# A change to a kernel

A Trainium2 kernel in raw Bass. Each change is traced through the code before it is run; then its result is given, and at the end why.

## The inputs

From the reference program:

~~~python
kernel_name = 'mk_macaron_d1_jaxref_r8_000ea0'
~~~

The reference program's inputs, by name, type and shape:

~~~text
L0_attn_x: float32 [4, 1024, 256]
L0_attn_Wq: float32 [256, 256]
L0_attn_bq: float32 [256]
L0_attn_Wk: float32 [256, 256]
L0_attn_bk: float32 [256]
L0_attn_Wv: float32 [256, 256]
L0_attn_bv: float32 [256]
L0_attn_Wo: float32 [256, 256]
L0_attn_bo: float32 [256]
L0_ffn_W1: float32 [1024, 256]
L0_ffn_W2: float32 [256, 1024]
L0_ffn_W3: float32 [1024, 256]
~~~

## The kernel

This version passes the check below. Parts that the changes do not touch are left out, as marked.

~~~python
from contextlib import ExitStack
import numpy as np
import concourse.bass as bass
from concourse import mybir
F32 = mybir.dt.float32
F32R = mybir.dt.float32r
I32 = mybir.dt.int32
ALU = mybir.AluOpType
ACT = mybir.ActivationFunctionType
AX = mybir.AxisListType
P = 128
B, S, D = 4, 1024, 256
HID = 1024
NH = 16
DH = D // NH
TOK = B * S
CH = 512
NC = TOK // CH
TPC = CH // P
KD = D // P
NHT = HID // P
EPS = 1e-5
QUADS = B * NH // 4
NB = S // P
NEG = -1e38
SCALE = float(DH) ** -0.5
def later(value):
    return not isinstance(value, int) or value > 0
def build_program(nc, x, w1t, w3t, w2t, wqkvo, bqk, bvo, cos_t, sin_t, hadamard, identity, causal, out):
    with ExitStack() as ctx:
        def sb(name, shape, dt=F32, scope=ctx):
            return scope.enter_context(nc.sbuf_tensor(name, shape, dt))
        def sem(name):
            return ctx.enter_context(nc.semaphore(name))
        dve_passed, pool_passed = sem("dve_passed"), sem("pool_passed")
        qk_d = nc.dram_tensor("qk_scratch", [2, 2, NC, D, CH], F32, kind="Internal").ap()
# ... lines 37 to 47 left out
        ps = ctx.enter_context(nc.psum_tensor("ps", [P, 8, CH], F32))
        GATE, LIN, YB, TB = (0, 1), (2, 3), 4, 6
# ... lines 50 to 54 left out
        with ExitStack() as scope:
# ... lines 56 to 62 left out
            with nc.Block() as block:
                @block.sync
                def _(sp):
# ... lines 66 to 75 left out
                def _(act):
# ... lines 77 to 83 left out
                    act.activation(w2_h[:], ps[:, 0:4, :].rearrange("p b (c d) -> p (b c) d", d=D), ACT.Identity,
                                   scale=0.5 / 32.0).then_inc(w2_h_ready, 1)
                @block.vector
                def _(dve):
# ... lines 88 to 97 left out
                    for n, (low, high, raw) in enumerate(((w1_l, w1_h, w1_raw), (w3_l, w3_h, w3_raw), (wp_l, wp_h, wp_raw))):
                        dve.wait_ge(high_ready, n + 1)
                        dve.tensor_tensor(low[:], raw[:], high[:].bitcast(F32), ALU.subtract).then_inc(low_ready, 1)
                    dve.wait_ge(w2_h_ready, 1)
                    dve.scalar_tensor_tensor(w2_l[:].rearrange("p c d -> p (c d)"),
                                             ps[:, 0:4, :].rearrange("p b n -> p (b n)"), 0.5 / 32.0,
                                             w2_h[:].bitcast(F32).rearrange("p c d -> p (c d)"),
                                             ALU.mult, ALU.subtract).then_inc(w2_l_ready, 1)
                @block.tensor
                def _(pe):
                    pe.wait_ge(had_ready, 1)
                    pe.wait_ge(w2x_ready, 1)
                    for c in range(NHT):
                        dst = ps[:, c // 2, (c % 2) * D:(c % 2 + 1) * D]
                        pe.matmul(dst, had[:], w2x_h[:, c, :], start=True, stop=False)
                        pe.matmul(dst, had[:], w2x_l[:, c, :], start=False, stop=True).then_inc(w2_ps_ready, 1)
        xin_loaded, xres_ready = sem("xin_loaded"), sem("xres_ready")
        stats_ready, var_ready, rstd_ready, xn_ready = sem("stats_ready"), sem("var_ready"), sem("rstd_ready"), sem("xn_ready")
        seed_ready, newton_step = sem("seed_ready"), sem("newton_step")
        xT_ready, xh_ready, xl_ready = sem("xT_ready"), sem("xh_ready"), sem("xl_ready")
        gate_ready, lin_ready, silu_ready, hid_ready = sem("gate_ready"), sem("lin_ready"), sem("silu_ready"), sem("hid_ready")
        hh_ready, hl_ready, y_ready, xo_ready, xo_stored = (
            sem("hh_ready"), sem("hl_ready"), sem("y_ready"), sem("xo_ready"), sem("xo_stored"))
# ... lines 121 to 140 left out
        def ln_stats(dve, src, f, n, stats_done, var_done, seed_done):
            for j in range(TPC):
                dve.bn_stats(f.stats[:, j, :], src[:, j, :]).then_inc(stats_done, 1)
# ... lines 144 to 170 left out
        def ln_scale(dve, dst, src, f, n, rstd_done, done):
            dve.wait_ge(rstd_done, n + 1)
            for j in range(TPC):
                ins = dve.tensor_scalar(dst[:, j, :], src[:, j, :], f.mv[:, j, 0:1], f.rstd[:, j:j + 1],
                                        ALU.subtract, ALU.mult)
            ins.then_inc(done, 1)
        def pe_transpose(pe, src, done):
            for k in range(KD):
                for j in range(TPC):
                    ins = pe.transpose(ps[:, TB + k, j * P:(j + 1) * P], src[:, j, k * P:(k + 1) * P], ident[:])
                ins.then_inc(done, 1)
        def pe_up(pe, f, n, hts, banks_free=None):
            for ht in hts:
                g, r = n * NHT + ht, ht % 2
                if ht == 0:
                    pe.wait_ge(xh_ready, KD * n + KD)
                    pe.wait_ge(xl_ready, KD * n + KD)
                    if banks_free is not None and later(banks_free[1]):
                        pe.wait_ge(*banks_free)
                for w_h, w_l, bank, freed, done in ((w1_h, w1_l, GATE[r], silu_ready, gate_ready),
                                                    (w3_h, w3_l, LIN[r], hid_ready, lin_ready)):
                    if later(g - 1):
                        pe.wait_ge(freed, g - 1)
                    cols = slice(ht * P, (ht + 1) * P)
                    for k in range(KD):
                        pe.matmul(ps[:, bank, :], w_h[:, k, cols], f.xh[:, k, :], start=(k == 0), stop=False)
                        pe.matmul(ps[:, bank, :], w_h[:, k, cols], f.xl[:, k, :], start=False, stop=False)
                        ins = pe.matmul(ps[:, bank, :], w_l[:, k, cols], f.xh[:, k, :], start=False, stop=(k == KD - 1))
                    ins.then_inc(done, 1)
        def pe_down(pe, f, n, tiles):
            for j in tiles:
                dst = ps[:, YB + j // 2, (j % 2) * D:(j % 2 + 1) * D]
                if j % 2 == 0 and later(2 * n - 1 + j // 2):
                    pe.wait_ge(xo_ready, 2 * n - 1 + j // 2)
                for ht in range(NHT):
                    if j == 0:
                        pe.wait_ge(hh_ready, NHT * n + ht + 1)
                        pe.wait_ge(hl_ready, NHT * n + ht + 1)
                    cols = slice(j * P, (j + 1) * P)
                    pe.matmul(dst, f.hh[:, ht, cols], w2_h[:, ht, :], start=(ht == 0), stop=False)
                    pe.matmul(dst, f.hh[:, ht, cols], w2_l[:, ht, :], start=False, stop=False)
                    ins = pe.matmul(dst, f.hl[:, ht, cols], w2_h[:, ht, :], start=False, stop=(ht == NHT - 1))
                ins.then_inc(y_ready, 1)
        def act_x_high(act, dst, n, transposed, done):
            for k in range(KD):
                act.wait_ge(transposed, KD * n + k + 1)
                act.activation(dst[:, k, :], ps[:, TB + k, :], ACT.Identity).then_inc(done, 1)
        def act_silu(act, f, n, ht):
# ... lines 219 to 222 left out
            act.activation(f.silu[:, r, :], ps[:, GATE[r], :], ACT.Silu).then_inc(silu_ready, 1)
        def act_hidden_high(act, f, n, ht):
# ... lines 225 to 228 left out
            act.activation(f.hh[:, ht, :], f.hid[:, r, :], ACT.Identity).then_inc(hh_ready, 1)
        def act_up(act, f, n, hts):
            for ht in hts:
                act_silu(act, f, n, ht)
                if ht:
                    act_hidden_high(act, f, n, ht - 1)
            if hts[-1] == NHT - 1:
                act_hidden_high(act, f, n, NHT - 1)
# ... lines 237 to 241 left out
        def dve_hidden(dve, f, n, hts):
            for ht in hts:
                g, r = n * NHT + ht, ht % 2
                dve.wait_ge(silu_ready, g + 1)
                dve.wait_ge(lin_ready, g + 1)
                if later(g - 1):
                    dve.wait_ge(hl_ready, g - 1)
                dve.tensor_tensor(f.hid[:, r, :], ps[:, LIN[r], :], f.silu[:, r, :], ALU.mult).then_inc(hid_ready, 1)
# ... lines 250 to 262 left out
        def pool_hidden_low(pool, f, n, hts):
            for ht in hts:
                g, r = n * NHT + ht, ht % 2
                pool.wait_ge(hh_ready, g + 1)
                pool.tensor_tensor(f.hl[:, ht, :], f.hid[:, r, :], f.hh[:, ht, :].bitcast(F32), ALU.subtract)\
                    .then_inc(hl_ready, 1)
        def rows(dram, c):
            return dram[bass.ts(c, CH), :].rearrange("(j p) d -> p j d", p=P)
        mid_stats, mid_var, mid_rstd, x1n_ready = sem("mid_stats"), sem("mid_var"), sem("mid_rstd"), sem("x1n_ready")
        mid_seed, mid_newton = sem("mid_seed"), sem("mid_newton")
        x1T_ready, x1h_ready, x1l_ready = sem("x1T_ready"), sem("x1h_ready"), sem("x1l_ready")
        proj_ready, qb_ready, v_ready, v_kept, v_stored = (
            sem("proj_ready"), sem("qb_ready"), sem("v_ready"), sem("v_kept"), sem("v_stored"))
# ... lines 276 to 283 stand in the diff
        with ExitStack() as scope:
            f = ffn_buffers(scope, 1)
# ... lines 286 to 293 left out
            cos_s, sin_s = sb("cos_s", [P, CH], F32, scope), sb("sin_s", [P, CH], F32, scope)
            qb = sb("qb", [P, 2, CH], F32, scope)
# ... lines 296 to 302 stand in the diff
                def _(sp):
                    def load_x(c):
                        if later(c):
                            sp.wait_ge(xres_ready, c)
                            sp.wait_ge(xn_ready, c)
                        sp.dma_start(f.xin[:], rows(x, c)).then_inc(xin_loaded, 16)
                    def load_tables(c):
                        if later(NPJ * c):
                            sp.wait_ge(rope_ready, NPJ * c)
                        sp.dma_start(cos_s[:], cos_t[:, bass.ts(c % 2, CH)]).then_inc(table_loaded, 16)
# ... lines 313 to 326 stand in the diff
                        sp.wait_ge(xo_ready, 2 * c + 2)
                        sp.dma_start(rows(x1_d, c), f.xo[:]).then_inc(xo_stored, 16)
                    load_x(0)
                    load_x(1)
# ... lines 331 to 337 left out
                    with sp.Fori(2, NC - 1) as c:
                        steady(c)
                    load_tables(NC - 2)
                    store_projections(NC - 2)
# ... lines 342 to 350 stand in the diff
                def _(pe):
                    def transpose_x(c):
                        pe.wait_ge(xn_ready, c + 1)
                        if later(TPC * (c - 1)):
# ... lines 355 to 359 left out
                    def project(c, silu_before, hid_before):
                        pe.wait_ge(x1h_ready, KD * c + KD)
                        pe.wait_ge(x1l_ready, KD * c + KD)
                        for j in range(NPJ):
                            which, e = j // KD, j % KD
                            bank, cols = PIECE_BANK[j], slice(e * P, (e + 1) * P)
# ... lines 366 to 369 left out
                            for k in range(KD):
                                pe.matmul(ps[:, bank, :], wp_h[:, which, k, cols], x1h[:, k, :], start=(k == 0), stop=False)
                                pe.matmul(ps[:, bank, :], wp_h[:, which, k, cols], x1l[:, k, :], start=False, stop=False)
                                ins = pe.matmul(ps[:, bank, :], wp_l[:, which, k, cols], x1h[:, k, :],
                                                start=False, stop=(k == KD - 1))
                            ins.then_inc(proj_ready, 1)
                        for j in range(TPC):
                            dst, cols = ps[:, TB + j // 2, (j % 2) * D:(j % 2 + 1) * D], slice(j * P, (j + 1) * P)
                            for k in range(KD):
                                pe.matmul(dst, x1h[:, k, cols], wp_h[:, 2, k, :], start=(k == 0), stop=False)
                                pe.matmul(dst, x1h[:, k, cols], wp_l[:, 2, k, :], start=False, stop=False)
                                ins = pe.matmul(dst, x1l[:, k, cols], wp_h[:, 2, k, :], start=False, stop=(k == KD - 1))
                            ins.then_inc(v_ready, 1)
# ... lines 383 to 405 left out
                    pe.wait_ge(qb_ready, NPJ * (NC - 1))
                    project(NC - 1, NHT * NC, NHT * NC)
                @block.scalar
                def _(act):
                    def biased(c, j):
                        m, r = NPJ * c + j, j % 2
                        act.wait_ge(proj_ready, m + 1)
                        if later(m - 1):
                            act.wait_ge(swap_ready, m - 1)
                            act.wait_ge(cos_ready, m - 1)
                        act.activation(qb[:, r, :], ps[:, PIECE_BANK[j], :], ACT.Identity,
                                       bias=bqk_s[:, j // KD, j % KD:j % KD + 1]).then_inc(qb_ready, 1)
# ... lines 418 to 426 stand in the diff
                            biased(c, j)
                            rope_high(c, j - 1)
                        rope_high(c, NPJ - 1)
# ... lines 430 to 446 left out
                def _(dve):
# ... lines 448 to 450 left out
                    def scale_in(c):
                        if later(KD * c):
                            dve.wait_ge(xT_ready, KD * c)
                        ln_scale(dve, f.xn, f.xin, f, c, rstd_ready, xn_ready)
# ... lines 455 to 460 stand in the diff
                    def swap_rows(c, j):
                        m, r = NPJ * c + j, j % 2
                        dve.wait_ge(qb_ready, m + 1)
                        if later(m - 1):
# ... lines 465 to 467 left out
                    def rotate(c, j):
# ... lines 469 to 477 left out
                        dve.tensor_tensor(rope[:, r, :], swap[:, r, :], qcos[:, r, :], ALU.add).then_inc(rope_ready, 1)
                    def projections(c):
# ... lines 480 to 484 left out
                        for j in range(TPC):
# ... lines 486 to 488 left out
                            dve.tensor_tensor(vaug[:, j, :, 0:DH],
                                              ps[:, TB + j // 2, (j % 2) * D:(j % 2 + 1) * D].rearrange("p (h d) -> p h d", d=DH),
                                              bvo_s[:, 0, :].rearrange("p (h d) -> p h d", d=DH), ALU.add).then_inc(v_kept, 1)
# ... lines 492 to 501 left out
                    dve_hidden(dve, f, 0, range(5, NHT))
                    dve_x_low(dve, f.xl, f.xh, 1, xh_ready, xl_ready)
                    dve_residual(dve, f, 0, 0)
# ... lines 505 to 511 stand in the diff
                        if not last:
                            scale_in(c + 1)
                        dve_hidden(dve, f, c, (4, 5))
# ... lines 515 to 523 left out
                    steady(1, False)
# ... lines 525 to 530 stand in the diff
                def _(pool):
                    def times_cos(c, j):
                        m, r = NPJ * c + j, j % 2
# ... lines 534 to 536 left out
                        if later(m - 1):
                            pool.wait_ge(rope_ready, m - 1)
                        pool.tensor_tensor(qcos[:, r, :], qb[:, r, :], cos_s[:], ALU.mult).then_inc(cos_ready, 1)
# ... lines 540 to 548 stand in the diff
                        for j in range(1, NPJ):
                            times_cos(c, j)
                            rope_low(c, j - 1)
                        rope_low(c, NPJ - 1)
# ... lines 553 to 569 left out
        q_loaded = [sem(f"q_loaded{a}") for a in range(3)]
# ... lines 571 to 583 stand in the diff
            w = P * (i + 1)
# ... lines 585 to 593 left out
        for h in range(4):
            for k in range(NP):
                ORDER.append(("piece", h, k))
                if h and k == 2:
# ... lines 598 to 603 stand in the diff
            kst = [[sb(f"kst{a}{h}", [P, S], F32R, scope) for h in range(4)] for a in range(3)]
# ... lines 605 to 615 stand in the diff
                    def load_quad(q, a):
# ... lines 617 to 635 stand in the diff
                    def load_negmax(q, a):
                        for h in range(4):
                            sp.wait_ge(max_ready, NO * q + TURN_AT[h] + 1)
                            sp.dma_start(qst[a][h // 2][96 + h % 2:97 + h % 2, :].bitcast(F32),
                                         negmax[:, h % 2, :].bitcast(F32)).then_inc(negmax_loaded[h % 2], 16)
                    def store_att(q, half):
                        b, u = q // 4, q % 4
                        sp.wait_ge(att_ready, 2 * q + half + 1)
                        for h in range(4):
                            sp.dma_start(att_d[2 * b + half, bass.ds(64 * u + DH * h, DH), :],
                                         att[32 * h:32 * h + DH, half, :]).then_inc(att_stored, 16)
                            sp.dma_start(sums[32 * h + 16 * half:32 * h + 16 * half + 16, :],
                                         att[32 * h + DH:32 * h + DH + 1, half, :]).then_inc(sums_loaded, 16)
                    def store_rec(q):
                        sp.wait_ge(rec_ready, q + 1)
# ... lines 651 to 659 stand in the diff
                            load_quad(q + 2, (a + 2) % 3)
                        if last < 2:
                            load_negmax(q + 1, (a + 1) % 3)
                        if later(q):
                            store_rec(q - 1)
                        store_att(q, 0)
                        store_att(q, 1)
# ... lines 667 to 675 left out
                    store_rec(QUADS - 1)
                    sp.wait_ge(att_stored, 16 * 8 * QUADS)
                    sp.wait_ge(rec_stored, 16 * QUADS)
                @block.tensor
# ... lines 680 to 691 stand in the diff
                                      kst[a][h][0:96, t0:t0 + cols], start=True, stop=True).then_inc(score_ready, 1)
                        else:
# ... lines 694 to 719 stand in the diff
                                continue
                            if i == 0 and later(2 * q - 1 + half):
                                pe.wait_ge(att_ready, 2 * q - 1 + half)
                            first = max(i * P, half * CH)
                            for h in range(4):
                                ins = pe.matmul(ps[32 * h:32 * h + 32, ATT + half, first - half * CH:CH],
                                                vq[a][:, i, h, :],
                                                prob[:, 4 * (i % 2) + h, first - i * P:half * CH + CH - i * P],
                                                start=(i == 0), stop=(i == 4 * half + 3), tile_position=(0, 32 * h))
                        if 1 in halves:
                            ins.then_inc(pv_ready, 1)
                    for n in range(NO):
                        first_pass(0, 0, 0, n)
                    def slot(q, a, j, more=True):
                        n = 0
                        for k in range(STEPS):
# ... lines 736 to 745 stand in the diff
                                values(q, a, j, i - 1, (1,))
                        values(q, a, j, NB - 1, (0, 1))
                    for q in range(3):
                        slot(q, q, 0)
                    with pe.Fori(1, QUADS // 3) as j:
                        for a in range(3):
                            slot(3 * j + a, a, j)
                    slot(QUADS - 1, 0, QUADS // 3, more=False)
# ... lines 754 to 769 stand in the diff
                            act.wait_ge(att_stored, 16 * 8 * q)
                            act.wait_ge(sums_loaded, 16 * 8 * q)
                        act.activation(att[:, half, :], ps[:, ATT + half, :], ACT.Identity).then_inc(att_ready, 1)
                    def slot(q):
                        for k in range(STEPS):
                            i, h = k // 4, k % 4
                            if i == 5 and h == 0:
                                evacuate(q, 0)
                            exponential(q, i, h)
                        evacuate(q, 1)
                    slot(0)
                    slot(1)
                    with act.Fori(1, QUADS // 2) as j:
                        slot(2 * j)
# ... lines 784 to 808 stand in the diff
                                dve.wait_ge(negmax_loaded[h % 2], 16 * (2 * q + h // 2))
                            dve.tensor_scalar(negmax[:, h % 2, :], ps[0:NB, bank, 0:P], -1.0, None, ALU.mult)\
                               .then_inc(max_ready, 1)
                            return
                        i, _, keys, _, diagonal = PIECES[k]
# ... lines 814 to 820 stand in the diff
                        if k == NP - 1:
                            dve.wait_ge(max_ready, s + 1)
                            dve.tensor_tensor(m[:, 4:8], m[:, 4:8], m[:, 8:12], ALU.max).then_inc(row_max_ready, 1)
                    def reciprocal(q):
                        dve.wait_ge(sums_loaded, 16 * 8 * (q + 1))
                        if later(q):
# ... lines 827 to 849 stand in the diff
                                               pattern=[[1, P]], channel_multiplier=-1).then_inc(masked_ready, 1)
        rec_loaded, att_loaded, bias_ready, norm_ready = sem("rec_loaded"), sem("att_loaded"), sem("bias_ready"), sem("norm_ready")
        ah_ready, al_ready, wo_ready, x2_ready = sem("ah_ready"), sem("al_ready"), sem("wo_ready"), sem("x2_ready")
        with ExitStack() as scope:
# ... lines 854 to 856 left out
            ah, al = sb("ah", [P, KD, CH], F32R, scope), sb("al", [P, KD, CH], F32R, scope)
# ... lines 858 to 869 stand in the diff
                            sp.dma_start(attn[:, k, :], att_d[c, k * P:(k + 1) * P, :]).then_inc(att_loaded, 16)
                            for h in range(8):
                                sp.dma_start(inv[DH * h:DH * (h + 1), k, :],
                                             rec_d[4 * b + 2 * k + h // 4, h % 4, bass.ts(half, CH)].partition_broadcast(DH))\
                                  .then_inc(rec_loaded, 16)
# ... lines 875 to 884 stand in the diff
                def _(pe):
                    def project(c):
                        pe.wait_ge(ah_ready, KD * c + KD)
                        pe.wait_ge(al_ready, KD * c + KD)
                        for j in range(TPC):
                            dst, cols = ps[:, TB + j // 2, (j % 2) * D:(j % 2 + 1) * D], slice(j * P, (j + 1) * P)
                            for k in range(KD):
                                pe.matmul(dst, ah[:, k, cols], wp_h[:, 3, k, :], start=(k == 0), stop=False)
                                pe.matmul(dst, ah[:, k, cols], wp_l[:, 3, k, :], start=False, stop=False)
                                ins = pe.matmul(dst, al[:, k, cols], wp_h[:, 3, k, :], start=False, stop=(k == KD - 1))
                            ins.then_inc(wo_ready, 1)
                    def transpose_x(c):
                        pe.wait_ge(xn_ready, NC + c + 1)
                        pe_transpose(pe, f.xn, xT_ready)
# ... lines 899 to 907 stand in the diff
                    pe_up(pe, f, 2 * NC - 1, range(NHT))
                    pe_down(pe, f, 2 * NC - 1, range(TPC))
                @block.scalar
                def _(act):
                    def split(c):
                        for k in range(KD):
                            act.wait_ge(norm_ready, KD * c + k + 1)
                            if k == 0 and later(TPC * c):
                                act.wait_ge(wo_ready, TPC * c)
                            act.activation(ah[:, k, :], attn[:, k, :], ACT.Identity).then_inc(ah_ready, 1)
# ... lines 918 to 925 stand in the diff
                def _(dve):
# ... lines 927 to 945 left out
                    dve_keep_residual(dve, f, NC)
# ... lines 947 to 958 stand in the diff
                    dve_hidden(dve, f, 2 * NC - 1, range(NHT))
                    dve_residual(dve, f, 2 * NC - 1, 16 * (2 * NC - 1))
                @block.gpsimd
                def _(pool):
# ... lines 963 to 971 left out
                    split(0)
# ... lines 973 to 983 stand in the diff
    theta = np.power(np.float32(10000.0), -np.arange(0, DH, 2, dtype=np.float32) / np.float32(DH)).astype(np.float32)
    angle = pos[None, :] * np.repeat(theta, 2)[:, None]
    sign = np.where(np.arange(DH) % 2 == 0, -1.0, 1.0).astype(np.float32)[:, None]
    return np.tile(np.cos(angle), (P // DH, 1)), np.tile(np.sin(angle) * sign, (P // DH, 1))
# ... lines 988 to 1015 left out
~~~

## The check

Each version is built for the chip and then run in the instruction-level simulator with its race detector on. The run must end, and the outputs must be finite and agree with the reference within bounds. A version can fail by a data race, a semaphore race, a deadlock, NaN or inf, wrong values, a read of memory that it has not written, or a refusal by the build. The simulator fills memory that was never written with NaN and refuses most reads of bytes that still belong to an earlier tile.

## Change 1, to the kernel above

~~~diff
--- before.py
+++ after.py
@@ -276,8 +276,8 @@
         table_loaded, swap_ready, sin_ready, cos_ready, rope_ready = (
             sem("table_loaded"), sem("swap_ready"), sem("sin_ready"), sem("cos_ready"), sem("rope_ready"))
         rope_h_ready, rope_l_ready = sem("rope_h_ready"), sem("rope_l_ready")
-        rope_h_stored = [sem(f"rope_h_stored{r}") for r in range(2)]
-        rope_l_stored = [sem(f"rope_l_stored{r}") for r in range(2)]
+        rope_h_stored = [sem(f"rope_h_stored{j}") for j in range(4)]
+        rope_l_stored = [sem(f"rope_l_stored{j}") for j in range(4)]
         ones_ready = sem("ones_ready")
         NPJ = 2 * KD
         PIECE_BANK = (GATE[0], LIN[0], GATE[1], LIN[1])
@@ -296,7 +296,7 @@
             swap = sb("swap", [P, 2, CH], F32, scope)
             qcos = sb("qcos", [P, 2, CH], F32, scope)
             rope = sb("rope", [P, 2, CH], F32, scope)
-            rope_h, rope_l = sb("rope_h", [P, 2, CH], F32R, scope), sb("rope_l", [P, 2, CH], F32R, scope)
+            rope_h, rope_l = sb("rope_h", [P, NPJ, CH], F32R, scope), sb("rope_l", [P, NPJ, CH], F32R, scope)
             vaug = sb("vaug", [P, TPC, NH, 32], F32, scope)
             with nc.Block() as block:
                 @block.sync
@@ -313,14 +313,14 @@
                         sp.dma_start(sin_s[:], sin_t[:, bass.ts(c % 2, CH)]).then_inc(table_loaded, 16)
                     def store_projections(c):
                         for j in range(NPJ):
-                            m, r = NPJ * c + j, j % 2
+                            m = NPJ * c + j
                             which, e = j // KD, j % KD
                             sp.wait_ge(rope_h_ready, m + 1)
-                            sp.dma_start(qk_d[0, which, c, e * P:(e + 1) * P, :], rope_h[:, r, :].bitcast(F32))\
-                              .then_inc(rope_h_stored[r], 16)
+                            sp.dma_start(qk_d[0, which, c, e * P:(e + 1) * P, :], rope_h[:, j, :].bitcast(F32))\
+                              .then_inc(rope_h_stored[j], 16)
                             sp.wait_ge(rope_l_ready, m + 1)
-                            sp.dma_start(qk_d[1, which, c, e * P:(e + 1) * P, :], rope_l[:, r, :].bitcast(F32))\
-                              .then_inc(rope_l_stored[r], 16)
+                            sp.dma_start(qk_d[1, which, c, e * P:(e + 1) * P, :], rope_l[:, j, :].bitcast(F32))\
+                              .then_inc(rope_l_stored[j], 16)
                         sp.wait_ge(v_kept, TPC * c + TPC)
                         sp.dma_start(rows(v_d, c), vaug[:].rearrange("p j h d -> p j (h d)")).then_inc(v_stored, 16)
                     def store_x1(c):
@@ -342,9 +342,9 @@
                     store_x1(NC - 1)
                     load_tables(NC - 1)
                     store_projections(NC - 1)
-                    for r in range(2):
-                        sp.wait_ge(rope_h_stored[r], 16 * NPJ * NC // 2)
-                        sp.wait_ge(rope_l_stored[r], 16 * NPJ * NC // 2)
+                    for j in range(NPJ):
+                        sp.wait_ge(rope_h_stored[j], 16 * NC)
+                        sp.wait_ge(rope_l_stored[j], 16 * NC)
                     sp.wait_ge(v_stored, 16 * NC)
                     sp.wait_ge(xo_stored, 16 * NC)
                 @block.tensor
@@ -418,9 +418,9 @@
                     def rope_high(c, j):
                         m, r = NPJ * c + j, j % 2
                         act.wait_ge(rope_ready, m + 1)
-                        if later(NPJ // 2 * c + j // 2):
-                            act.wait_ge(rope_h_stored[r], 16 * (NPJ // 2 * c + j // 2))
-                        act.activation(rope_h[:, r, :], rope[:, r, :], ACT.Identity).then_inc(rope_h_ready, 1)
+                        if later(16 * c):
+                            act.wait_ge(rope_h_stored[j], 16 * c)
+                        act.activation(rope_h[:, j, :], rope[:, r, :], ACT.Identity).then_inc(rope_h_ready, 1)
                     def projections(c):
                         biased(c, 0)
                         for j in range(1, NPJ):
@@ -455,6 +455,7 @@
                     def norm_mid(c):
                         dve.wait_ge(xo_ready, 2 * c + 2)
                         ln_stats(dve, f.xo, mid, c, mid_stats, mid_var, mid_seed)
+                    def scale_mid(c):
                         if later(KD * c):
                             dve.wait_ge(x1T_ready, KD * c)
                         ln_scale(dve, x1n, f.xo, mid, c, mid_rstd, x1n_ready)
@@ -505,7 +506,9 @@
                     dve_keep_residual(dve, f, 1)
                     norm_mid(0)
                     def steady(c, last):
-                        dve_hidden(dve, f, c, range(3))
+                        dve_hidden(dve, f, c, range(2))
+                        scale_mid(c - 1)
+                        dve_hidden(dve, f, c, (2,))
                         if not last:
                             norm_in(c + 1)
                         dve_hidden(dve, f, c, (3,))
@@ -525,6 +528,7 @@
                     with dve.Fori(2, NC - 1) as c:
                         steady(c, False)
                     steady(NC - 1, True)
+                    scale_mid(NC - 1)
                     dve_x_low(dve, x1l, x1h, NC - 1, x1h_ready, x1l_ready)
                     projections(NC - 1)
                 @block.gpsimd
@@ -540,9 +544,9 @@
                     def rope_low(c, j):
                         m, r = NPJ * c + j, j % 2
                         pool.wait_ge(rope_h_ready, m + 1)
-                        if later(NPJ // 2 * c + j // 2):
-                            pool.wait_ge(rope_l_stored[r], 16 * (NPJ // 2 * c + j // 2))
-                        pool.tensor_tensor(rope_l[:, r, :], rope[:, r, :], rope_h[:, r, :].bitcast(F32), ALU.subtract)\
+                        if later(16 * c):
+                            pool.wait_ge(rope_l_stored[j], 16 * c)
+                        pool.tensor_tensor(rope_l[:, j, :], rope[:, r, :], rope_h[:, j, :].bitcast(F32), ALU.subtract)\
                             .then_inc(rope_l_ready, 1)
                     def projections(c):
                         times_cos(c, 0)
@@ -571,13 +575,13 @@
         k_loaded = [sem(f"k_loaded{a}") for a in range(3)]
         vq_loaded = [sem(f"vq_loaded{a}") for a in range(3)]
         causal_loaded = sem("causal_loaded")
-        zero_ready, stacks_ready = sem("zero_ready"), sem("stacks_ready")
+        constants_ready = {0: sem("constants_ready_vector"), 2: sem("constants_ready_gpsimd")}
         score_ready, max_ready, row_max_ready = sem("score_ready"), sem("max_ready"), sem("row_max_ready")
         negmax_loaded = [sem(f"negmax_loaded{r}") for r in range(2)]
         keyed_ready, prob_ready, masked_ready = sem("keyed_ready"), sem("prob_ready"), sem("masked_ready")
         pv_ready, att_ready, att_stored = sem("pv_ready"), sem("att_ready"), sem("att_stored")
         sums_loaded, rec_ready, rec_stored = sem("sums_loaded"), sem("rec_ready"), sem("rec_stored")
-        KEYED, SCORE, ATT = 0, 4, 6
+        KEYED, SCORE, ATT = 0, 3, 6
         STEPS = 4 * NB
         PIECES = []
         for i in range(NB):
@@ -598,6 +602,10 @@
                     ORDER.append(("turn", h - 1, 0))
         ORDER.append(("turn", 3, 0))
         NO = len(ORDER)
+        SHARE = (6, 8, 7, 7, 7, 7, 7, 3)
+        STEP_PIECES = [(2 if S - (k // 4) * P > CH else 1) for k in range(STEPS)]
+        PIECE_AT = [sum(STEP_PIECES[:k]) for k in range(STEPS + 1)]
+        NK = PIECE_AT[STEPS]
         TURN_AT = [ORDER.index(("turn", h, 0)) for h in range(4)]
         with ExitStack() as scope:
             qst = [[sb(f"qst{a}{g}", [P, S], F32R, scope) for g in range(2)] for a in range(3)]
@@ -605,11 +613,21 @@
             vq = [sb(f"vq{a}", [P, NB, 4, 32], F32, scope) for a in range(3)]
             prob = sb("prob", [P, 8, S], F32, scope)
             causal_s = sb("causal_s", [P, CH], F32, scope)
-            junk = sb("junk", [P, 2, CH], F32, scope)
+            junk = sb("junk", [P, 3, CH], F32, scope)
             part_max = sb("part_max", [P, 2, 16], F32, scope)
             negmax = sb("negmax", [NB, 2, P], F32R, scope)
             att = sb("att", [P, 2, CH], F32, scope)
             sums, rec = sb("sums", [P, 32], F32, scope), sb("rec", [P, 32], F32, scope)
+            CONSTANTS = 5
+            def stack_constants(eng, heads):
+                ready = constants_ready[heads[0]]
+                for a in range(3):
+                    even, odd = kst[a][heads[0]], kst[a][heads[1]]
+                    for m, (rows_, value) in enumerate(((even[:], 0.0), (even[96:97, :], 1.0), (odd[:], 0.0),
+                                                        (odd[96:98, :], 1.0), (odd[96:97, :], 0.0))):
+                        if CONSTANTS * a + m:
+                            eng.wait_ge(ready, CONSTANTS * a + m)
+                        eng.memset(rows_.bitcast(F32), value).then_inc(ready, 1)
             with nc.Block() as block:
                 @block.sync
                 def _(sp):
@@ -617,19 +635,17 @@
                         b, u = q // 4, q % 4
                         if later(q - 2):
                             sp.wait_ge(pv_ready, NB * (q - 2))
-                        for half in range(2):
-                            cols = slice(half * CH, (half + 1) * CH)
-                            for part, row in ((0, 0), (1, 32), (0, 64)):
-                                for g in range(2):
-                                    sp.dma_start(qst[a][g][row:row + 32, cols].bitcast(F32),
-                                                 qk_d[part, 0, 2 * b + half, bass.ds(64 * u + 32 * g, 32), :])\
-                                      .then_inc(q_loaded[a], 16)
-                            for part, row in ((0, 0), (0, 32), (1, 64)):
-                                for h in range(4):
-                                    r = row + DH * (h % 2)
-                                    sp.dma_start(kst[a][h][r:r + DH, cols].bitcast(F32),
-                                                 qk_d[part, 1, 2 * b + half, bass.ds(64 * u + DH * h, DH), :])\
-                                      .then_inc(k_loaded[a], 16)
+                        for part, row in ((0, 0), (1, 32), (0, 64)):
+                            for g in range(2):
+                                sp.dma_start(qst[a][g][row:row + 32, :].bitcast(F32).rearrange("r (u t) -> r u t", u=2),
+                                             qk_d[part, 0, bass.ds(2 * b, 2), bass.ds(64 * u + 32 * g, 32), :]
+                                             .rearrange("u r t -> r u t")).then_inc(q_loaded[a], 16)
+                        for part, row in ((0, 0), (0, 32), (1, 64)):
+                            for h in range(4):
+                                r = row + DH * (h % 2)
+                                sp.dma_start(kst[a][h][r:r + DH, :].bitcast(F32).rearrange("r (u t) -> r u t", u=2),
+                                             qk_d[part, 1, bass.ds(2 * b, 2), bass.ds(64 * u + DH * h, DH), :]
+                                             .rearrange("u r t -> r u t")).then_inc(k_loaded[a], 16)
                         sp.dma_start(vq[a][:].rearrange("p n h d -> p n (h d)"),
                                      v_d[bass.ts(b, S), bass.ts(u, P)].rearrange("(n p) f -> p n f", p=P))\
                           .then_inc(vq_loaded[a], 16)
@@ -651,9 +667,12 @@
                         sp.dma_start(rec_d[q, :, :].rearrange("h (p n) -> (h p) n", n=32), rec[:])\
                           .then_inc(rec_stored, 16)
                     sp.dma_start(causal_s[:], causal).then_inc(causal_loaded, 16)
-                    sp.wait_ge(stacks_ready, 1)
-                    load_quad(0, 0)
-                    load_quad(1, 1)
+                    for a in range(2):
+                        for ready in constants_ready.values():
+                            sp.wait_ge(ready, CONSTANTS * (a + 1))
+                        load_quad(a, a)
+                    for ready in constants_ready.values():
+                        sp.wait_ge(ready, CONSTANTS * 3)
                     load_negmax(0, 0)
                     def slot(q, a, last=0):
                         if last < 1:
@@ -680,12 +699,12 @@
                 def _(pe):
                     def first_pass(q, a, j, n):
                         kind, h, k = ORDER[n]
-                        s, bank = NO * q + n, SCORE + n % 2
+                        s, bank = NO * q + n, SCORE + (NO * a + n) % 3
                         if n == 0:
-                            pe.wait_ge(q_loaded[a], 16 * 12 * (j + 1))
-                            pe.wait_ge(k_loaded[a], 16 * 24 * (j + 1))
-                        if later(s - 1):
-                            pe.wait_ge(max_ready, s - 1)
+                            pe.wait_ge(q_loaded[a], 16 * 6 * (j + 1))
+                            pe.wait_ge(k_loaded[a], 16 * 12 * (j + 1))
+                        if later(s - 2):
+                            pe.wait_ge(max_ready, s - 2)
                         if kind == "piece":
                             i, t0, _, cols, _ = PIECES[k]
                             pe.matmul(ps[:, bank, 0:cols], qst[a][h // 2][0:96, i * P:(i + 1) * P],
@@ -694,26 +713,26 @@
                             pe.wait_ge(row_max_ready, 4 * q + h + 1)
                             pe.transpose(ps[0:NB, bank, 0:P], part_max[:, h % 2, 0:NB], ident[:]).then_inc(score_ready, 1)
                     def keyed(q, a, i, h):
-                        g, r = STEPS * q + 4 * i + h, h % 2
                         if i == 0:
                             pe.wait_ge(negmax_loaded[h % 2], 16 * (2 * q + h // 2 + 1))
-                        if later(g - 1):
-                            pe.wait_ge(prob_ready, g - 1)
                         w = S - i * P
                         rows_used = 97 + h % 2
                         lhs = kst[a][h][0:rows_used, i * P:(i + 1) * P]
-                        n = 2 if w > CH else 1
+                        n = STEP_PIECES[4 * i + h]
                         for b in range(n):
+                            at = PIECE_AT[4 * i + h] + b
+                            if later(NK * q + at - 2):
+                                pe.wait_ge(prob_ready, NK * q + at - 2)
                             cols = w // n
                             s0 = i * P + b * cols
                             if cols < 256:
                                 s0, cols = S - 256, 256
-                            ins = pe.matmul(ps[:, KEYED + 2 * r + b, 0:cols], lhs, qst[a][h // 2][0:rows_used, s0:s0 + cols],
-                                            start=True, stop=True)
-                        ins.then_inc(keyed_ready, 1)
+                            pe.matmul(ps[:, KEYED + at % 3, 0:cols], lhs, qst[a][h // 2][0:rows_used, s0:s0 + cols],
+                                      start=True, stop=True).then_inc(keyed_ready, 1)
                     def values(q, a, j, i, halves):
                         if i == 0 and 0 in halves:
                             pe.wait_ge(vq_loaded[a], 16 * (j + 1))
+                        pe.wait_ge(prob_ready, NK * q + PIECE_AT[4 * i + 4])
                         pe.wait_ge(masked_ready, STEPS * q + 4 * i + 4)
                         for half in halves:
                             if half * CH + CH <= i * P:
@@ -736,10 +755,9 @@
                             i, h = k // 4, k % 4
                             keyed(q, a, i, h)
                             if more:
-                                for _ in range(2):
-                                    if n < NO:
-                                        first_pass(q + 1, (a + 1) % 3, j + (a + 1) // 3, n)
-                                        n += 1
+                                for _ in range(SHARE[i] * (h + 1) // 4 - SHARE[i] * h // 4):
+                                    first_pass(q + 1, (a + 1) % 3, j + (a + 1) // 3, n)
+                                    n += 1
                             if i and h == 1:
                                 values(q, a, j, i - 1, (0,))
                             if i and h == 2:
@@ -754,16 +772,18 @@
                 @block.scalar
                 def _(act):
                     def exponential(q, i, h):
-                        g, r = STEPS * q + 4 * i + h, h % 2
-                        act.wait_ge(keyed_ready, g + 1)
                         if h == 0 and later(NB * q + i - 1):
                             act.wait_ge(pv_ready, NB * q + i - 1)
                         w = S - i * P
-                        n = 2 if w > CH else 1
+                        n = STEP_PIECES[4 * i + h]
                         skip = 256 - w if w < 256 else 0
-                        src = ps[:, KEYED + 2 * r:KEYED + 2 * r + n, skip:skip + w // n]
-                        dst = prob[:, 4 * (i % 2) + h, 0:w].rearrange("p (n w) -> p n w", n=n)
-                        act.activation(dst, src, ACT.Exp, scale=SCALE).then_inc(prob_ready, 1)
+                        cols = w // n
+                        for b in range(n):
+                            at = PIECE_AT[4 * i + h] + b
+                            act.wait_ge(keyed_ready, NK * q + at + 1)
+                            act.activation(prob[:, 4 * (i % 2) + h, b * cols:(b + 1) * cols],
+                                           ps[:, KEYED + at % 3, skip:skip + cols], ACT.Exp, scale=SCALE)\
+                               .then_inc(prob_ready, 1)
                     def evacuate(q, half):
                         act.wait_ge(pv_ready, NB * q + 4 * half + 4)
                         if later(q):
@@ -784,25 +804,12 @@
                         slot(2 * j + 1)
                 @block.vector
                 def _(dve):
-                    for a in range(3):
-                        for g in range(2):
-                            dve.memset(qst[a][g][:].bitcast(F32), 0.0)
-                        for h in range(4):
-                            dve.memset(kst[a][h][:].bitcast(F32), 0.0).then_inc(zero_ready, 1)
-                    dve.wait_ge(zero_ready, 12)
-                    for a in range(3):
-                        for h in range(4):
-                            ins = dve.memset(kst[a][h][96:97 + h % 2, :].bitcast(F32), 1.0)
-                    ins.then_inc(zero_ready, 1)
-                    dve.wait_ge(zero_ready, 13)
-                    for a in range(3):
-                        for h in (1, 3):
-                            ins = dve.memset(kst[a][h][96:97, :].bitcast(F32), 0.0)
-                    ins.then_inc(stacks_ready, 1)
+                    stack_constants(dve, (0, 1))
                     dve.wait_ge(causal_loaded, 16)
-                    def first_pass(q, n):
+                    def first_pass(q, a, n):
                         kind, h, k = ORDER[n]
-                        s, bank, m = NO * q + n, SCORE + n % 2, part_max[:, h % 2, :]
+                        ring = (NO * a + n) % 3
+                        s, bank, m = NO * q + n, SCORE + ring, part_max[:, h % 2, :]
                         dve.wait_ge(score_ready, s + 1)
                         if kind == "turn":
                             if later(2 * q + h // 2):
@@ -814,7 +821,7 @@
                         to = m[:, i:i + 1] if i < 4 or not diagonal else m[:, 4 + i:5 + i]
                         if diagonal:
                             dve.sem_inc(dve_passed)
-                            dve.tensor_tensor_reduce(junk[:, n % 2, 0:keys], ps[:, bank, 0:keys], causal_s[:, CH - keys:CH],
+                            dve.tensor_tensor_reduce(junk[:, ring, 0:keys], ps[:, bank, 0:keys], causal_s[:, CH - keys:CH],
                                                      1.0, -3e38, ALU.add, ALU.max, to).then_inc(max_ready, 1)
                         else:
                             dve.tensor_reduce(to, ps[:, bank, 0:keys], AX.X, ALU.max).then_inc(max_ready, 1)
@@ -827,23 +834,29 @@
                             dve.wait_ge(rec_stored, 16 * q)
                         dve.reciprocal(rec[:], sums[:]).then_inc(rec_ready, 1)
                     for n in range(NO):
-                        first_pass(0, n)
-                    for n in range(NO):
-                        first_pass(1, n)
-                    with dve.Fori(2, QUADS) as q:
+                        first_pass(0, 0, n)
+                    def slot(q, a):
                         for n in range(NO // 2):
-                            first_pass(q, n)
-                        reciprocal(q - 2)
+                            first_pass(q + 1, (a + 1) % 3, n)
+                        if later(q):
+                            reciprocal(q - 1)
                         for n in range(NO // 2, NO):
-                            first_pass(q, n)
+                            first_pass(q + 1, (a + 1) % 3, n)
+                    for q in range(3):
+                        slot(q, q)
+                    with dve.Fori(1, QUADS // 3) as j:
+                        for a in range(3):
+                            slot(3 * j + a, a)
                     reciprocal(QUADS - 2)
                     reciprocal(QUADS - 1)
                 @block.gpsimd
                 def _(pool):
+                    stack_constants(pool, (2, 3))
+                    pool.wait_ge(constants_ready[2], CONSTANTS * 3)
                     with pool.Fori(0, QUADS) as q:
                         for k in range(STEPS):
                             i, h = k // 4, k % 4
-                            pool.wait_ge(prob_ready, STEPS * q + k + 1)
+                            pool.wait_ge(prob_ready, NK * q + PIECE_AT[k] + 1)
                             pool.sem_inc(pool_passed)
                             block_ = prob[:, 4 * (i % 2) + h, 0:P]
                             pool.affine_select(out=block_, in_=block_, compare_op=ALU.is_ge, fill=0.0, base=0,
@@ -858,12 +871,13 @@
             with nc.Block() as block:
                 @block.sync
                 def _(sp):
-                    def load(c):
-                        b, half = c // 2, c % 2
+                    def load_x(c):
                         if later(c):
                             sp.wait_ge(xres_ready, NC + c)
                             sp.wait_ge(xn_ready, NC + c)
                         sp.dma_start(f.xin[:], rows(x1_d, c)).then_inc(xin_loaded, 16)
+                    def load_attention(c):
+                        b, half = c // 2, c % 2
                         if later(c):
                             sp.wait_ge(al_ready, KD * c)
                         for k in range(KD):
@@ -875,10 +889,15 @@
                     def store(c):
                         sp.wait_ge(xo_ready, 2 * (NC + c) + 2)
                         sp.dma_start(rows(out, c), f.xo[:]).then_inc(xo_stored, 16)
-                    load(0)
-                    with sp.Fori(0, NC - 1) as c:
-                        load(c + 1)
+                    load_attention(0)
+                    load_x(0)
+                    load_attention(1)
+                    with sp.Fori(0, NC - 2) as c:
+                        load_x(c + 1)
+                        load_attention(c + 2)
                         store(c)
+                    load_x(NC - 1)
+                    store(NC - 2)
                     store(NC - 1)
                     sp.wait_ge(xo_stored, 16 * 2 * NC)
                 @block.tensor
@@ -899,9 +918,9 @@
                     project(0)
                     transpose_x(0)
                     with pe.Fori(0, NC - 1) as c:
-                        pe_up(pe, f, NC + c, (0, 1))
+                        pe_up(pe, f, NC + c, range(4))
                         project(c + 1)
-                        pe_up(pe, f, NC + c, range(2, NHT))
+                        pe_up(pe, f, NC + c, range(4, NHT))
                         pe_down(pe, f, NC + c, (0, 1))
                         transpose_x(c + 1)
                         pe_down(pe, f, NC + c, (2, 3))
@@ -918,8 +937,9 @@
                     split(0)
                     act_x_high(act, f.xh, NC, xT_ready, xh_ready)
                     with act.Fori(0, NC - 1) as c:
+                        act_up(act, f, NC + c, (0, 1))
                         split(c + 1)
-                        act_up(act, f, NC + c, range(NHT))
+                        act_up(act, f, NC + c, range(2, NHT))
                         act_x_high(act, f.xh, NC + c + 1, xT_ready, xh_ready)
                     act_up(act, f, 2 * NC - 1, range(NHT))
                 @block.vector
@@ -947,12 +967,13 @@
                     dve_x_low(dve, f.xl, f.xh, NC, xh_ready, xl_ready)
                     with dve.Fori(0, NC - 1) as c:
                         n = NC + c
+                        dve_hidden(dve, f, n, (0,))
                         normalise(c + 1)
-                        dve_hidden(dve, f, n, (0, 1, 2))
+                        dve_hidden(dve, f, n, range(1, 4))
                         attention_out(c + 1)
-                        dve_hidden(dve, f, n, (3,))
+                        dve_hidden(dve, f, n, (4, 5))
                         scale_in(c + 1)
-                        dve_hidden(dve, f, n, range(4, NHT))
+                        dve_hidden(dve, f, n, (6, 7))
                         dve_x_low(dve, f.xl, f.xh, n + 1, xh_ready, xl_ready)
                         dve_residual(dve, f, n, 16 * n)
                         dve_keep_residual(dve, f, n + 1)
@@ -973,11 +994,12 @@
                     add_bias(0)
                     ln_rstd(pool, f, NC, seed_ready, newton_step, rstd_ready)
                     with pool.Fori(0, NC - 1) as c:
+                        pool_hidden_low(pool, f, NC + c, (0,))
                         split(c + 1)
                         add_bias(c + 1)
-                        pool_hidden_low(pool, f, NC + c, range(3))
+                        pool_hidden_low(pool, f, NC + c, range(1, 4))
                         ln_rstd(pool, f, NC + c + 1, seed_ready, newton_step, rstd_ready)
-                        pool_hidden_low(pool, f, NC + c, range(3, NHT))
+                        pool_hidden_low(pool, f, NC + c, range(4, NHT))
                     pool_hidden_low(pool, f, 2 * NC - 1, range(NHT))
 def rotary_tables():
     pos = np.arange(S, dtype=np.float32)
~~~

### Trace

1. Hunks.
- 276, 296, 313, 342, 418, 540: `rope_h`, `rope_l` and their `*_stored` semaphores go from 2 slots to 4, indexed by `j`.
- 455, 505, 525: `scale_mid` is split out of `norm_mid` and moved later.
- 571: `constants_ready` replaces `zero_ready` and `stacks_ready`; `SCORE` 4 → 3.
- 598: `SHARE`, `STEP_PIECES`, `PIECE_AT`, `NK`.
- 605: `junk` gets 3 slots; `stack_constants`.
- 617, 651: merged quad loads; new start waits.
- 680, 694, 736: score ring of 3, keyed ring of 3, per-piece semaphores.
- 754: `exponential` per piece.
- 784 to 827: the `qst` memset goes; DVE slots; Pool memsets.
- 858 to 973: last phase reordered.

2. Rope slots. Each `*_stored[j]` gains 16 per chunk and has one DMA in flight. `rope_high(c, j)` waits `16 * c`, the store of chunk c-1; the final wait is 16·8 = 128. Who else reads `rope_h[:, j]`? `rope_low(c-1, j)` on Pool. Previously the distance was two pieces; now it is four. `rope_ready` m+1 comes from `rotate`, which overwrites `rope[:, r]`, also read by `rope_low(m-2)`. The waits of `rotate` (lines 469 to 477) are left out. `later(16 * c)` skips c = 0 only.

3. `scale_mid(c-1)` reads `f.xo` inside `steady(c)`, before chunk c's residual, and waits `x1T_ready >= KD*(c-1)` and `mid_rstd`. It moved later on DVE, after `dve_hidden(c, 0..1)`, which, of PE's work for chunk c, needs only `pe_up(c, 0..1)`. The place of the PE transpose of `x1n` (lines 383 to 405) is left out, so a cycle there cannot be shown.

4. Is any unwritten row of `qst` read once its memset is gone? `load_quad` writes rows 0:32, 32:64, 64:96 over all 1024 columns. `load_negmax` writes row `96 + h % 2`. `first_pass` reads 0:96. `keyed` reads `0:97 + h % 2`: h = 0 reads row 96 after `negmax_loaded[0] >= 16`; h = 1 reads rows 96 and 97, having waited `negmax_loaded[1]`, with row 96 covered by the h = 0 wait earlier on PE. h = 2, 3 wait 32 and do the same on `qst[a][1]`. Every row read has a writer, and row 96 times the zero in `odd[96:97]` is finite.

5. `stack_constants`: each memset waits for the previous one on its own semaphore, values 1..14, total 15. This covers the GpSimd case, where the Trainium skill, GPSIMD Engine Reference, warns that consecutive Pool instructions are no barrier between cores. Start partitions are 0 and 96, SBUF only. SP waits 5, 10, 15 on both semaphores before loading sets 0, 1, 2. PE reads of `kst` follow `k_loaded`, whose DMAs follow those waits.

6. Load counts: 3·2 = 6 q DMAs and 3·4 = 12 k DMAs per quad, matching `16 * 6` and `16 * 12`. Shapes are [32, 2, 512] on both sides, partition on dim 0, last dim contiguous. The next load of set a waits `pv_ready >= NB*(q-2)`, so counts do not mix.

7. Constants. `SHARE` sums to 52, which must equal `NO`. With w = 128(i+1), i = 0..3 give one piece and i = 4..7 two, so 12 pieces, agreeing with `part_max` columns 4:8 and 8:12; 4·12 + 4 turns = 52. The construction lines are left out. `STEP_PIECES`: S − 128i > 512 for i = 0..3, so NK = 16·2 + 16 = 48, divisible by 3, and `at % 3` is continuous across quads.

8. Score ring. s = 52q + n, ring = (52a + n) % 3 with a = q % 3, so ring = s % 3. Banks 3, 4, 5; keyed uses 0, 1, 2; `ATT` 6, 7: no overlap. PE waits `max_ready >= s - 2`, meaning ops 0..s-3 are done, the previous reader of that bank. DVE uses the same ring. `junk[:, ring]` is rewritten at s after `score_ready >= s+1`, itself after op s-3.

9. Does the looser wait free `part_max` too early? The turn for head h-1 comes at s, just after piece (h, 2), and reads `part_max[:, (h-1) % 2]` after `row_max_ready`. Head h+1 rewrites it many ops later, behind `score_ready` of later PE ops. Turn 3 is last (n = 51); the next writer of slot 1 is piece (1, 0) of the next quad, n = 12, after DVE's wait on that turn's `score_ready`. Closed.

10. Keyed ring. Global piece g = 48q + at; PE waits `prob_ready >= g - 2` (exp g-3, same bank). ACT waits `keyed_ready >= g + 1`. i = 1: w = 896, cols 448. i = 7: w = 128, skip 128, unchanged logic.

11. Pool now waits only for the first piece, `PIECE_AT[k] + 1`, and touches columns 0:128. First pieces are 512, 448, 384, 320 wide for i = 0..3 and at least 128 after; the second exp writes from `cols` upward, disjoint. The second piece is covered for PE by the new `prob_ready >= PIECE_AT[4i+4]` wait in `values`.

12. Deadlock in attention? `values(i-1)` at step (i, 1) needs pieces of row i-1, all issued. Exp (i, 0) waits `pv_ready >= 8q + i - 1`, which is values(i-2), issued at step (i-1, 2). `keyed(i, 2)` with two pieces waits on exps of (i, 0) and (i, 1): available. ACT's `evacuate(q, 0)` at i = 5 waits `pv_ready >= 8q + 4`, issued at (4, 2), and `att_stored >= 128q`, issued by SP in slot q-1 after `load_negmax(q)` and `store_rec(q-2)`. DVE in `slot(q)` runs half of first pass q+1 (n < 26), then `reciprocal(q-1)`, needing `sums_loaded` of q-1, also SP slot q-1. That precedes everything in SP slot q. DVE's turn h waits for the negmax load two turns back, issued in order in `load_negmax(q)` for turns 0 and 1 and in `load_negmax(q+1)` for turns 2 and 3. DVE slots run q = 0..14, giving first passes 1..15 and reciprocals 0..13, then 14, 15.

13. Last phase, SP. `load_attention(1)` waits `al_ready >= 2`, from the prologue `split(0)`. Trip c: `load_x(c+1)` waits `xres_ready`, `xn_ready >= NC + c + 1`; for c = 0 the prologue supplies them. `load_attention(c+2)` waits for Pool `split(c+1)`, early in trip c, needing ACT `split(c+1)`, `normalise(c+1)` and attention c+1, already issued. `store(c)` follows; `dve_residual(n)` needs only store c-1, issued one trip earlier. Trips 0..5 load x 1..6 and attention 2..7; `load_x(7)` comes before `store(6)` and needs the keep of chunk 6, done in trip 5.

14. Last phase, compute. PE `pe_up` ht 3 needs `silu_ready` for ht 1 and hidden 1. DVE: hidden 0, `normalise`, hidden 1..3. ACT: silu 0, silu 1, high 0, `split`, silu 2, high 1, silu 3. Hidden 2 needs `hl_ready` for ht 0, first on Pool. Hidden 3 needs low 1, after Pool `split` and `add_bias(c+1)`, whose waits (`ah`, `xin`) are left out; the earlier order also placed them first. `project(c+1)` needs both splits only. `attention_out` follows hidden 3, and `pe_up` 4, 5 follow `project`. `scale_in` waits for Pool `ln_rstd`, after low 3, which needs high 3, issued after silu 4: PE ht 4 needs hidden 2. No cycle is found.

15. No fault is shown by the printed lines. The riskiest new access is the PE read of `qst` rows 96:98 without the memset, closed by `pe.wait_ge(negmax_loaded[h % 2], ...)`; next is the early Pool mask, closed by the added `prob_ready` wait in `values`. The remaining doubt lies in unseen waits of steps 2, 3 and 14. The forecast is a pass.

Verdict before the run: it passes the check (chance of passing: 72 in 100).

### Result

The version passed the check.

## Why change 1 passed

A near version failed with a data race:

~~~text
RaceCondition: Serialization hazard (Pool instruction with Q7 core 0 writing SBUF partitions 96-111 then Pool instruction with Q7 core 6 writing SBUF partitions 96-111): the earlier instruction is Pool instruction #330 and engine Pool is only synchronized with Pool instructions through #329 when the current instruction issues; two Q7 cores both reading, or both writing, the same 16 SBUF partitions at the same time can corrupt data and hang the Pool engine (seen on trn2 hardware). Make the Pool engine wait for the earlier instruction's completion before it issues the current one.
Earlier instruction:
[cut]
~~~

From that version to this one (the hunks that bear on the fault; one other is left out):

~~~diff
--- before.py
+++ after.py
@@ -576,5 +576,5 @@
         vq_loaded = [sem(f"vq_loaded{a}") for a in range(3)]
         causal_loaded = sem("causal_loaded")
-        zero_ready, stacks_ready = {0: sem("zero_ready0"), 2: sem("zero_ready2")}, sem("stacks_ready")
+        constants_ready = {0: sem("constants_ready_vector"), 2: sem("constants_ready_gpsimd")}
         score_ready, max_ready, row_max_ready = sem("score_ready"), sem("max_ready"), sem("row_max_ready")
         negmax_loaded = [sem(f"negmax_loaded{r}") for r in range(2)]
@@ -619,13 +619,14 @@
             att = sb("att", [P, 2, CH], F32, scope)
             sums, rec = sb("sums", [P, 32], F32, scope), sb("rec", [P, 32], F32, scope)
+            CONSTANTS = 5
             def stack_constants(eng, heads):
+                ready = constants_ready[heads[0]]
                 for a in range(3):
-                    for h in heads:
-                        eng.memset(kst[a][h][:].bitcast(F32), 0.0).then_inc(zero_ready[heads[0]], 1)
-                    eng.wait_ge(zero_ready[heads[0]], 4 * a + 2)
-                    for h in heads:
-                        eng.memset(kst[a][h][96:97 + h % 2, :].bitcast(F32), 1.0).then_inc(zero_ready[heads[0]], 1)
-                    eng.wait_ge(zero_ready[heads[0]], 4 * a + 4)
-                    eng.memset(kst[a][heads[1]][96:97, :].bitcast(F32), 0.0).then_inc(stacks_ready, 1)
+                    even, odd = kst[a][heads[0]], kst[a][heads[1]]
+                    for m, (rows_, value) in enumerate(((even[:], 0.0), (even[96:97, :], 1.0), (odd[:], 0.0),
+                                                        (odd[96:98, :], 1.0), (odd[96:97, :], 0.0))):
+                        if CONSTANTS * a + m:
+                            eng.wait_ge(ready, CONSTANTS * a + m)
+                        eng.memset(rows_.bitcast(F32), value).then_inc(ready, 1)
             with nc.Block() as block:
                 @block.sync
@@ -849,4 +853,5 @@
                 def _(pool):
                     stack_constants(pool, (2, 3))
+                    pool.wait_ge(constants_ready[2], CONSTANTS * 3)
                     with pool.Fori(0, QUADS) as q:
                         for k in range(STEPS):
~~~

The change moves half of the `kst` memsets to GpSimd through `stack_constants(pool, (2, 3))`. Its five memsets per set overlap in partitions 96 to 111, some on different tensors: `even[:]`, `even[96:97, :]`, `odd[:]`, `odd[96:98, :]`, `odd[96:97, :]`. The line `eng.wait_ge(ready, CONSTANTS * a + m)` makes each one wait for the completion of the one before (values 1 to 14 of 15), and `pool.wait_ge(constants_ready[2], CONSTANTS * 3)` does the same before the first `affine_select`.

The near version waited only on `4 * a + 2` and `4 * a + 4`. The last memset of a set, on `kst[a][heads[1]][96:97, :]`, incremented `stacks_ready`, which Pool never waited for, and a full 128-partition memset followed directly. That is likely the pair reported: core 0, then core 6, both writing partitions 96-111.

The rule comes from the message: two Q7 cores must not both write, or both read, the same 16 partitions at once. The Trainium skill, GPSIMD Engine Reference, states only the case of a read after another core's write. Before the change these memsets all ran on VectorE. No run on the chip is shown.

The trace in hindsight. The forecast was right. Step 5 decided it: the chained waits 1 to 14 are the lines that separate this version from the failing one. It cited the skill's read-after-write warning, which is a different case from the write-write rule in the message, and it passed over the wait on `CONSTANTS * 3` before the Pool mask loop. The last step ranked the `qst` rows first and omitted the Pool memsets. Step 6 is false in one detail: the 12 k loads move `DH` = 16 rows each, so their shape is [16, 2, 512] and only the q loads are [32, 2, 512]; both sides still match, so its conclusion stands. Steps 2, 3 and 14 rested on left-out waits, and step 7 inferred `NO` = 52 from left-out lines; the simulator pass settles these doubts for the check only.

To carry over. When memsets move to GpSimd, check every Pool pair whose partitions overlap, consecutive or not, even on different tensors and especially where one starts at partition 96, for a wait or an explicit drain that covers the earlier one's completion, including the step from the last memset to the next Pool instruction.
